# A change to a kernel

A Trainium2 kernel in raw Bass. Each change is traced through the code before it is run; then its result is given, and at the end why.

## The inputs

From the reference program:

~~~python
kernel_name = 'mk_cond_resid_d1_seqx_r4_1c5ae6'
~~~

The reference program's inputs, by name, type and shape:

~~~text
x: float32 [128, 64, 256]
cond_1024: float32 [128, 256]
L0_cond_w_q: float32 [256, 256]
L0_cond_b_q: float32 [256]
L0_cond_w_k: float32 [256, 256]
L0_cond_b_k: float32 [256]
L0_cond_w_v: float32 [256, 256]
L0_cond_b_v: float32 [256]
L0_cond_w_o: float32 [256, 256]
L0_cond_b_o: float32 [256]
L0_cond_w_f1: float32 [256, 1024]
L0_cond_b_f1: float32 [1024]
L0_cond_w_f2: float32 [1024, 256]
L0_cond_b_f2: float32 [256]
L0_cond_w_ada: float32 [256, 1536]
L0_cond_b_ada: float32 [1536]
~~~

## The kernel

This version passes the check below. Parts that the changes do not touch are left out, as marked.

~~~python
import math
from contextlib import ExitStack
import numpy as np
import concourse.bass as bass
from concourse import mybir
F32 = mybir.dt.float32
BF16 = mybir.dt.bfloat16
F16 = mybir.dt.float16
ALU = mybir.AluOpType
ACT = mybir.ActivationFunctionType
AX = mybir.AxisListType
P = 128
# ... lines 13 to 22 left out
def after(eng, sem, count):
    if isinstance(count, int) and count <= 0:
        return
    eng.wait_ge(sem, count)
def build(nc, x, cond, w_q, b_q, w_k, b_k, w_v, b_v, w_o, b_o, w_f1, b_f1, w_f2, b_f2, w_ada, b_ada, out):
    B, S, D = x.shape
# ... lines 29 to 34 left out
    T = B // TB
    HALF = T // 2
    GROUP = 4
# ... lines 38 to 43 left out
    with ExitStack() as ctx:
# ... lines 45 to 48 left out
        def sem(name):
            return ctx.enter_context(nc.semaphore(name))
# ... lines 51 to 53 left out
        x_all = sb("x_all", [P, T, D])
# ... lines 55 to 84 left out
        ident = sb("ident", [P, P])
# ... lines 86 to 129 left out
        diags = [[(b[:, 0:P], b[:, P:2 * P]) for b in pair] for pair in (
# ... lines 131 to 162 left out
            "p (a j d) -> p a j d", a=4, j=2)
        p_t = ps("p_t", [P, 512])
        p_o = ps("p_o", [P, 1024])
        p_oh = p_o[:, :].rearrange("p (b n) -> p b n", b=TB)[:, :, 0:G * VW].rearrange("p b (g n) -> p b g n", n=VW)
        p_oz = ps("p_oz", [P, 512])
        p_qkv = ps("p_qkv", [P, 1024])
        p_s = ps("p_s", [P, 1024])
        s_bank = [p_s[:, 0:512], p_s[:, 512:1024], p_o[:, 0:512], p_o[:, 512:1024]]
        cond_in = sem("cond_in"); wada_in = sem("wada_in"); bada_in = sem("bada_in")
        w1_in = sem("w1_in"); w2_in = sem("w2_in"); b1_in = sem("b1_in")
        wqkv_in = sem("wqkv_in"); rows_in = sem("rows_in")
        x_in = [sem(f"x_in{k}") for k in range(8)]
        ident_made = sem("ident_made"); consts_made = sem("consts_made")
        condT_psum = sem("condT_psum"); condT_made = sem("condT_made")
        ada_psum = sem("ada_psum"); ada_made = sem("ada_made"); scale_plus = sem("scale_plus")
        mod_stored = sem("mod_stored"); ada_stored = sem("ada_stored")
        w1T_psum = sem("w1T_psum"); w1T_made = sem("w1T_made"); b1rep_made = sem("b1rep_made")
        ffw_psum = sem("ffw_psum"); ffw_made = sem("ffw_made"); ff_bias_made = sem("ff_bias_made")
        ones_set = sem("ones_set")
        bn_done = sem("bn_done")
        vec_step = sem("vec_step"); vec_asks = sem("vec_asks"); act_answers = sem("act_answers")
        mod_in = [sem(f"mod_in{k}") for k in range(2)]
        gate_in = [sem(f"gate_in{k}") for k in range(2)]
        ln_half = sem("ln_half"); t_ready = sem("t_ready"); t_squared = sem("t_squared")
        rt_ready = sem("rt_ready"); ln_rows = sem("ln_rows"); ct_ready = sem("ct_ready")
        tT_psum = sem("tT_psum"); tT_ready = sem("tT_ready")
        qkv_psum = sem("qkv_psum"); u_ready = sem("u_ready"); u_squared = sem("u_squared")
        heads_summed = sem("heads_summed"); rows_summed = sem("rows_summed"); roots_ready = sem("roots_ready"); rlim_ready = sem("rlim_ready")
        ln_taken = sem("ln_taken"); y0_ready = sem("y0_ready"); newton = sem("newton"); fac_ready = sem("fac_ready");
        qk_ready = sem("qk_ready"); high_ready = sem("high_ready"); low_ready = sem("low_ready"); again_ready = sem("again_ready"); v_ready = sem("v_ready")
        rows_begun = sem("rows_begun"); qkT_in = [sem(f"qkT_in{k}") for k in range(2)]
        s_psum = sem("s_psum"); p_ready = sem("p_ready")
        attend_begun = sem("attend_begun"); o_psum = sem("o_psum"); rden_ready = sem("rden_ready"); o_ready = sem("o_ready")
        oT_psum = sem("oT_psum"); oT_ready = sem("oT_ready")
        z_psum = sem("z_psum"); zg_ready = sem("zg_ready")
        xg_summed = sem("xg_summed"); z_squared = sem("z_squared"); zg_squared = sem("zg_squared")
        stats_kept = sem("stats_kept")
        late_step = sem("late_step"); late_asks = sem("late_asks"); late_answers = sem("late_answers"); late_made = sem("late_made")
        factors_made = sem("factors_made"); alpha_made = sem("alpha_made"); sums_made = sem("sums_made")
        moment_step = sem("moment_step")
        mod2_in = [sem(f"mod2_in{k}") for k in range(2)]
        gate2_in = [sem(f"gate2_in{k}") for k in range(2)]
        bias_cleared = sem("bias_cleared"); bo_part = sem("bo_part"); bo3_ready = sem("bo3_ready"); bias_part = sem("bias_part")
        xa_ready = sem("xa_ready"); x1_ready = sem("x1_ready"); ln2_half = sem("ln2_half")
        t2_ready = sem("t2_ready"); t2_squared = sem("t2_squared"); rt2_ready = sem("rt2_ready"); ct2_ready = sem("ct2_ready")
        t2s_ready = sem("t2s_ready"); t2T_psum = sem("t2T_psum"); t2T_ready = sem("t2T_ready")
        ff_psum = sem("ff_psum"); qf_ready = sem("qf_ready"); hh_ready = sem("hh_ready"); rh_ready = sem("rh_ready"); ch_ready = sem("ch_ready")
        ff_ready = sem("ff_ready"); fg_ready = sem("fg_ready")
# ... lines 211 to 217 stand in the diff
        EARLY, LATE = slice(0, T - 2 * GROUP), slice(T - 2 * GROUP, T)
        cols = [slice(0, T)]
        def row(k):
            lo, hi = cols[0].start, cols[0].stop
            if k >= 26:
                return bn[:, :, :].rearrange("p t k -> p (t k)")[:, (k - 26) * T + lo:(k - 26) * T + hi]
            return arrays[:, k, lo:hi]
        x_t = x.rearrange("(t b) s d -> (b s) t d", b=TB)
        out_t = out.rearrange("(t b) s d -> (b s) t d", b=TB)
        def bcast(vec, n):
            return vec.rearrange("(a n) -> a n", a=1).broadcast_to([P, n])
        def mod_row(i, b, lo, hi):
            return mod_dram[bass.ds(TB * i + b, 1), lo:hi].broadcast_to([S, hi - lo])
        def pair_row(dram, i, b):
            row_ = dram[bass.ds(i, 1), b, :, :].rearrange("a j n -> a (j n)")
            return row_.broadcast_to([S, row_.shape[-1]])
        L_A, L_B, L_C, L_D, L_E, L_H, L_L, L_G = 0, 1, 2, 3, 4, 5, 6, 7
        FIRST = 8
# ... lines 236 to 241 stand in the diff
        LATE_TANH, LATE_LN = 7, 20
        def run_slots(eng, slot, first, items, slots):
            for s in range(first):
                slot(s // 2, s % 2)
            with eng.Fori(first // 2, items // 2) as h:
                slot(h, 0)
                slot(h, 1)
            for s in range(items, slots):
                slot(s // 2, s % 2)
        def count(n):
            return min(n, T) if isinstance(n, int) else n
        def run_tiles(eng, slot):
            run_slots(eng, slot, FIRST, T, T + L_G)
        def run_pairs(eng, slot, last=M_O):
            for s in range(HALF + last):
                slot(s // TURN, s % TURN)
        def on(h, off, lag, items=T):
            return not isinstance(h, int) or 0 <= 2 * h + off - lag < items
        def at_start(h, off):
            return isinstance(h, int) and h == 0 and off == 0
        def last_tile(h, off, lag):
            return isinstance(h, int) and 2 * h + off - lag == T - 1
        def on2(h, off, lag):
            return not isinstance(h, int) or 0 <= TURN * h + off - lag < HALF
        def on_sum(h, off, lag):
            return not isinstance(h, int) or 0 <= TURN * h + off - lag < HALF - TAIL
        def group_at(h, off, lag):
            if (off - lag) % GROUP or not on2(h, off, lag):
                return None
            return (TURN // GROUP) * h + (off - lag) // GROUP
        def parity(off, lag):
            return ((off - lag) % TURN) // GROUP
        def boundary_stages(eng, step, tt, ts, stt, fused, reciprocal, ask, take, take_rsq):
            sm = lambda k: stats[:, cols[0], k]
            add = lambda dst, a, b, f: step(eng.tensor_tensor(row(dst), a, b, f))
            def moments_of_z():
                step(eng.tensor_scalar(row(W0), sm(0), EPS2, None, ALU.max))
                ask()
                step(eng.tensor_scalar(row(ZMEAN), sm(1), 1.0 / D, None, ALU.mult))
                tt(ZVAR, ZMEAN, ZMEAN, ALU.mult)
                fused(ZVAR, sm(3), 1.0 / D, row(ZVAR), ALU.mult, ALU.subtract)
            def clipped_z():
                take_rsq(W4)
                ts(W4, W4, AM, ALU.mult, 1.0, ALU.min)
                tt(W5, W4, W4, ALU.mult)
                add(W0, row(W5), sm(3), ALU.mult)
                ts(W0, W0, EPS2, ALU.max)
                ask()
# ... lines 290 to 356 left out
        def _(sp):
            sp.dma_start(condr, cond[:, :]).then_inc(cond_in, 16)
            sp.dma_start(wada, w_ada.rearrange("(c p) n -> p c n", p=P)).then_inc(wada_in, 16)
            sp.dma_start(bada, b_ada.rearrange("(a n) -> a n", a=1)).then_inc(bada_in, 16)
            for k in range(8):
                n = T // 8
                sp.dma_start(x_all[:, n * k:n * k + n, :], x_t[:, n * k:n * k + n, :]).then_inc(x_in[k], 16)
            for k, (w, b) in enumerate(((w_q, b_q), (w_k, b_k), (w_v, b_v))):
                sp.dma_start(wqkv[:, :, k * D:k * D + D], w.rearrange("(c p) n -> p c n", p=P)).then_inc(wqkv_in, 16)
                sp.dma_start(bqkv[:, k * D:k * D + D], bcast(b, D)).then_inc(wqkv_in, 16)
            for e in range(2):
                sp.dma_start(wo[:, e, :], w_o.rearrange("(g e d) n -> e g d n", e=2, d=HD)[e]).then_inc(rows_in, 16)
            sp.dma_start(bo_left, b_o.rearrange("(a n) -> a n", a=1).broadcast_to([3, D])).then_inc(rows_in, 16)
            sp.dma_start(b2[:, :], bcast(b_f2, D)).then_inc(rows_in, 16)
            sp.wait_ge(mod_stored, 16)
            def slot(h, off):
                if on(h, off, L_A):
                    i, k = 2 * h + off, off % 2
                    after(sp, t_ready, i - 1)
                    for b in range(TB):
                        sp.dma_start(mod[S * b:S * b + S, k, :], mod_row(i, b, 0, 2 * D)).then_inc(mod_in[k], 16)
                if on(h, off, L_H):
                    i, k = 2 * h + off - L_H, (off - L_H) % 2
                    sp.wait_ge(again_ready, 2 * i + 2)
                    if last_tile(h, off, L_H):
                        sp.wait_ge(s_psum, i)
                    sp.sem_inc(rows_begun, 1)
                    sp.dma_start(qkTs[0 if last_tile(h, off, L_H) else k].rearrange("p a g n -> p (a g) n"),
                                 qk4s[k].rearrange("p a h r d -> p (a h r d)"), transpose=True).then_inc(qkT_in[k], 16)
                if on(h, off, L_H):
                    i, k = 2 * h + off - L_H, (off - L_H) % 2
                    after(sp, zg_ready, i - 1)
                    for b in range(TB):
                        sp.dma_start(gate[S * b:S * b + S, k, :], mod_row(i, b, 2 * D, 3 * D)).then_inc(gate_in[k], 16)
            run_tiles(sp, slot)
            def slot2(h, off):
                if on2(h, off, M_A):
                    i, k = TURN * h + off - M_A, (off - M_A) % 2
                    if i == 1:
                        sp.wait_ge(o_psum, T)
                    after(sp, t2_ready, 2 * (i - 1))
                    for b in range(TB):
                        sp.dma_start(mods2[k][S * b:S * b + S, :, :].rearrange("p j n -> p (j n)"),
                                     pair_row(mod2_dram, i, b)).then_inc(mod2_in[k], 16)
                if on2(h, off, M_Q):
                    i, k = TURN * h + off - M_Q, (off - M_Q) % 2
                    if i == 0:
                        sp.wait_ge(zg_ready, T)
                        sp.wait_ge(u_ready, T)
                    after(sp, fg_ready, 2 * (i - 1))
                    for b in range(TB):
                        sp.dma_start(gates2[k][S * b:S * b + S, :, :].rearrange("p j n -> p (j n)"),
                                     pair_row(gate2_dram, i, b)).then_inc(gate2_in[k], 16)
                if on2(h, off, M_S):
# ... lines 411 to 416 stand in the diff
            sp.wait_ge(ada_stored, 64)
            sp.wait_ge(t_ready, T)
            run_pairs(sp, slot2, M_S)
            sp.wait_ge(out_stored, 16 * HALF)
        @block.gpsimd
        def _(pool):
            pool.memset(ident[:, :], 0.0).then_inc(ident_made, 1)
            pool.wait_ge(ident_made, 1)
            pool.affine_select(out=ident[:, :], in_=ident[:, :], compare_op=ALU.not_equal, fill=1.0,
                               base=0, pattern=[[-1, P]], channel_multiplier=1).then_inc(ident_made, 1)
            pool.memset(c_fac[:, 0:2 * H], -0.5 * AM * QK_UP)
            pool.memset(c_fac[:, 2 * H:3 * H], -0.5 * AM / RATIO)
            pool.memset(c_fac[:, 3 * H:3 * H + 2], -0.5 * AM * RATIO * QK_UP)
            pool.memset(c_fac[:, 3 * H + 2:NF], -0.5 * AM)
            pool.memset(c_lim[:, 0:2], RATIO * QK_UP)
            pool.memset(c_lim[:, 2:3], 1.0)
            pool.memset(c_three[:, :], 3.0)
            pool.memset(c_mhalf[:, :], -0.5)
            pool.memset(c_mone[:, :], -1.0)
            pool.memset(c_tiny[:, :], LN_TINY).then_inc(consts_made, 1)
            pool.memset(ff_bias[:, :], 0.0).then_inc(bias_cleared, 1)
            pool.memset(ones16[:, :], 1.0).then_inc(bias_cleared, 1)
            pool.memset(bo3[:, :], 0.0).then_inc(bias_cleared, 1)
            pool.wait_ge(consts_made, 1)
            pool.memset(v[:, :, :, :], 1.0).then_inc(ones_set, 1)
            def token_root(i, k):
                pool.wait_ge(t_squared, i + 1)
                after(pool, ct_ready, i - 1)
                pool.tensor_tensor(rt[:, k:k + 1], ss_t[:, k:k + 1], c_mhalf[:, 0:1], ALU.pow).then_inc(rt_ready, 1)
            def head_roots(i):
                pool.wait_ge(y0_ready, i + 1)
                pool.wait_ge(rows_summed, i + 1)
                after(pool, roots_ready, i)
                pool.tensor_tensor(nw[:, 0, :], y0[:, :], y0[:, :], ALU.mult).then_inc(newton, 1)
                pool.wait_ge(newton, 4 * i + 1)
                pool.tensor_tensor(nw[:, 1, :], nw[:, 0, :], hs[:, :], ALU.mult).then_inc(newton, 1)
                pool.wait_ge(newton, 4 * i + 2)
                pool.tensor_tensor(nw[:, 2, :], nw[:, 1, :], c_three[:, :], ALU.subtract).then_inc(newton, 1)
                pool.wait_ge(newton, 4 * i + 3)
                pool.tensor_tensor(nw[:, 3, :], nw[:, 2, :], y0[:, :], ALU.mult).then_inc(newton, 1)
                pool.wait_ge(newton, 4 * i + 4)
                after(pool, fac_ready, i)
                pool.tensor_tensor(roots[:, :], nw[:, 3, :], c_fac[:, :], ALU.mult).then_inc(roots_ready, 1)
            def scale_v(i, k):
                pool.wait_ge(fac_ready, i + 1)
                pool.wait_ge(ones_set, 1)
                after(pool, o_psum, i - 1)
                pool.tensor_tensor(v[:, k, :, 0:HD], u[:, k, 2 * D:3 * D].rearrange("p (h d) -> p h d", d=HD),
                                   fac[:, 2 * H:3 * H].unsqueeze(2).broadcast_to([P, H, HD]), ALU.mult).then_inc(v_ready, 1)
            def low_parts(i, k, half):
# ... lines 467 to 470 left out
                low = bass.AP(big.tensor, big.offset + 2 * HD, [[8 * H * HD, P], [4 * H * HD - HD, 2], [4 * HD, H], [1, HD]])
# ... lines 472 to 489 left out
            def keep_stats(i, k):
# ... lines 491 to 493 left out
                pool.tensor_copy(stats[:, bass.ds(i, 1), :].rearrange("p a n -> p (a n)"), st[:, k, :]).then_inc(stats_kept, 1)
# ... lines 495 to 515 left out
            def output_roots(g, q):
                pool.wait_ge(ff_squared, 2 * GROUP * g + 2 * GROUP)
# ... lines 518 to 525 left out
            def scaled_sums(g, q):
                pool.wait_ge(th_ready, g + 1)
                pool.wait_ge(fin_step, FIN_STEPS * g + 5)
                pool.wait_ge(fg_squared, 2 * GROUP * g + 2 * GROUP)
                pool.wait_ge(xf_summed, 2 * GROUP * g + 2 * GROUP)
# ... lines 531 to 537 left out
            def divisor(g):
                f = lambda k: fin[:, k, :]
                xx1 = arrays[:, XX1, bass.ds(2 * GROUP * g, 2 * GROUP)]
# ... lines 541 to 544 left out
            def quotients(g, q):
                f = lambda k: fin[:, k, :]
                omx1 = arrays[:, OMX1, bass.ds(2 * GROUP * g, 2 * GROUP)]
                after(pool, diag_ready, 4 * GROUP * (g - 1))
# ... lines 549 to 555 left out
            def slot2(h, off):
                slots = TURN * h + off
# ... lines 558 to 710 left out
        def _(act):
# ... lines 712 to 714 left out
            for k in range(FC // 2):
                act.wait_ge(w1T_psum, k + 1)
                act.activation(w1T[:, 2 * k:2 * k + 2, :].rearrange("p c n -> p (c n)"),
                               s_bank[2 + k % 2][:, :], ACT.Copy).then_inc(w1T_made, 1)
            act.wait_ge(ada_psum, 1)
            act.activation(ada[:, 0:4 * D], p_qkv[:, :], ACT.Copy).then_inc(ada_made, 1)
            act.activation(ada[:, 4 * D:6 * D], p_oz[:, :], ACT.Copy).then_inc(ada_made, 1)
# ... lines 722 to 746 left out
            act.activation(bb[:, :], p_t[:, 2:3], ACT.Copy).then_inc(ffw_made, 1)
            for m in range(C):
                act.activation(wff[:, m, OUT_COLS], p_s[:, m * 512:m * 512 + D], ACT.Copy).then_inc(ffw_made, 1)
                act.activation(wff[:, m, 3 * P * m:3 * P * m + P], s_bank[2 + m][:, m * P:m * P + P], ACT.Copy).then_inc(ffw_made, 1)
            act.activation(wff[:, 0, 3 * P:4 * P], s_bank[2][:, P:2 * P], ACT.Copy, scale=2.0).then_inc(ffw_made, 1)
            act.activation(bias_left[0:3, OUT_COLS], p_oz[0:3, 0:D], ACT.Copy).then_inc(ffw_made, 1)
            act.activation(bias_left[0:3, :].rearrange("p (b n) -> p b n", n=P)[:, NORM_COLS, :],
                           p_oz[0:3, D:2 * D].rearrange("p (b n) -> p b n", n=P), ACT.Copy, scale=2.0).then_inc(ffw_made, 1)
            def high_parts(i, k, half):
                act.wait_ge(qk_ready, 2 * i + 2)
                after(act, qkT_in[k], 16 * half)
                act.activation(qk4s[k][:, :, :, 0, :], qk[:, :].rearrange("p (a h d) -> p a h d", a=2, d=HD), ACT.Copy).then_inc(high_ready, 1)
            def evac_oT(i):
                act.wait_ge(oT_psum, i + 1)
                after(act, z_psum, i)
                act.activation(oT[:, :, :, :].rearrange("p e b s -> p b e s"), p_oz[:, 0:D].rearrange("p (b e s) -> p b e s", b=TB, e=2),
                               ACT.Copy).then_inc(oT_ready, 1)
            def evac_tT(i, k):
                act.wait_ge(tT_psum, i + 1)
                after(act, qkv_psum, i - 1)
                act.activation(tT[:, k, :, :].rearrange("p c n -> p (c n)"), p_t[:, 0:D], ACT.Copy).then_inc(tT_ready, 1)
# ... lines 768 to 788 left out
            def square_zg(i, k):
                act.wait_ge(zg_ready, i + 1)
                after(act, zg_squared, i)
                act.activation(junk[:, 2, :], g_all[:, bass.ds(i, 1), :].rearrange("p a d -> p (a d)"),
# ... lines 793 to 826 left out
                if on(h, off, L_G):
                    square_zg(2 * h + off - L_G, (off - L_G) % 2)
            run_tiles(act, slot)
            def scale_x(i, j):
                n = 2 * i + j
                if n == LATE.start:
                    act.wait_ge(late_made, 1)
                after(act, x1_ready, n - 1)
                act.activation(xa[:, j, :], x_all[:, bass.ds(n, 1), :].rearrange("p a d -> p (a d)"), ACT.Copy,
                               scale=arrays[:, ALPHA, bass.ds(n, 1)]).then_inc(xa_ready, 1)
            act.wait_ge(alpha_made, 1)
            for j in range(2):
                scale_x(0, j)
            rsq()
            def square_t2(i, j, k):
                n = 2 * i + j
                act.wait_ge(t2_ready, n + 1)
                after(act, rt2_ready, i)
                after(act, t2_squared, n - 1)
                act.activation(junk2[:, 0, j, :], t2[:, k, j, :], ACT.Square, accum_out=ss2[:, j:j + 1]).then_inc(t2_squared, 1)
            def clip_rows(i, j, k):
                act.wait_ge(ct2_ready, i + 1)
                after(act, qf_ready, 2 * (i - 1))
                after(act, t2T_psum, i - 1)
                act.activation(t2s[:, k, j, :], t2[:, k, j, :], ACT.Copy, scale=ct2[:, k, j:j + 1]).then_inc(t2s_ready, 1)
            def evac_t2T(i, k):
                act.wait_ge(t2T_psum, i + 1)
                after(act, ff_psum, 2 * (i - 1))
                act.activation(t2T[:, k, :, :, :].rearrange("p j c n -> p (j c n)"), p_t[:, :], ACT.Copy).then_inc(t2T_ready, 1)
            def square_ff(i, j, q, col):
                n = 2 * i + j
                act.wait_ge(ff_ready, n + 1)
                after(act, ff_squared, n - 1)
                act.activation(junk2[:, 1, j, :], ff[:, j, :], ACT.Square, accum_out=fst[:, q, 0, col + j:col + j + 1]).then_inc(ff_squared, 1)
            def square_fg(i, j, r, q, col):
                n = 2 * i + j
                act.wait_ge(fg_ready, n + 1)
                after(act, fg_squared, n - 1)
                act.activation(junk2[:, 2, j, :], fgs[r][:, j, :], ACT.Square, accum_out=fst[:, q, 1, col + j:col + j + 1]).then_inc(fg_squared, 1)
            def tanh_norm(g):
                act.wait_ge(fin_step, FIN_STEPS * g + 5)
                act.activation(th[:, :], fin[:, 4, :], ACT.Tanh).then_inc(th_ready, 1)
            def diagonals(i, j, k, q, col, g):
                if j == 0:
                    act.wait_ge(al2_ready, g + 1)
                    act.wait_ge(be2_ready, g + 1)
                    after(act, out_psum, i - 1)
                for n, fac2 in enumerate((al2, be2)):
# ... lines 875 to 881 stand in the diff
                    for j in range(2):
                        scale_x(slots - M_A, j)
                if on2(h, off, M_Q):
                    for j in range(2):
                        clip_rows(slots - M_Q, j, (off - M_Q) % 2)
                if on_sum(h, off, M_D):
                    diag_of = ((off - M_D) % 2, parity(off, M_D), 2 * ((off - M_D) % GROUP),
                               (TURN // GROUP) * h + (off - M_D) // GROUP)
                    diagonals(slots - M_D, 0, *diag_of)
                if on2(h, off, M_Q):
                    evac_t2T(slots - M_Q, (off - M_Q) % 2)
                if on_sum(h, off, M_D):
                    diagonals(slots - M_D, 1, *diag_of)
                if on_sum(h, off, M_O):
                    evac_out(slots - M_O, (off - M_O) % 2)
                if on2(h, off, M_A):
                    for j in range(2):
                        square_t2(slots - M_A, j, (off - M_A) % 2)
                if group_at(h, off, M_P) is not None:
                    tanh_norm(group_at(h, off, M_P))
                if slots == LATE_TANH:
                    cols[0] = LATE
                    act.wait_ge(late_asks, 1)
                    act.activation(row(W8), row(W7), ACT.Tanh).then_inc(late_answers, 1)
                if slots == LATE_LN:
                    act.wait_ge(late_asks, 2)
                    act.preload_act_table_set("natural_log_exp_and_others")
                    act.activation(row(W8), row(W7), ACT.Ln).then_inc(late_answers, 1)
                    act.preload_act_table_set("exp_and_others")
                if on2(h, off, M_B):
                    q, col = parity(off, M_B), 2 * ((off - M_B) % GROUP)
                    for j in range(2):
                        square_ff(slots - M_B, j, q, col)
                    for j in range(2):
                        square_fg(slots - M_B, j, (off - M_B) % TURN, q, col)
            act.preload_act_table_set("exp_and_others")
            act.wait_ge(factors_made, 1)
            run_pairs(act, slot2)
        @block.tensor
        def _(pe):
            pe.wait_ge(ident_made, 2)
            pe.wait_ge(cond_in, 16)
            for c in range(C):
                pe.transpose(p_t[:, c * P:c * P + P], condr[:, c * P:c * P + P], ident[:, :])
            pe.wait_ge(b1_in, 16)
            pe.transpose(p_t[:, D:D + FC], b1row, ident[0:FC, 0:FC]).then_inc(condT_psum, 1)
            pe.wait_ge(w1_in, 16)
            for k in range(FC // 2):
                after(pe, w1T_made, k - 1)
                for m in range(4):
                    fc, c = 2 * k + m // 2, m % 2
                    mm = pe.transpose(s_bank[2 + k % 2][:, m * P:m * P + P], w1[:, c, fc * P:fc * P + P], ident[:, :])
# ... lines 934 to 952 left out
            for m in range(C):
                w1Tm = lambda fc: w1T[:, fc, m * P:m * P + P]
                inner_sum(p_s[:, m * 512:m * 512 + D], w1Tm, lambda fc: w2[:, fc, :])
                inner_sum(s_bank[2 + m][:, m * P:D], w1Tm, lambda fc: w1T[:, fc, m * P:D])
# ... lines 957 to 962 left out
            def transpose_t(i):
                pe.wait_ge(t_ready, i + 1)
                after(pe, tT_ready, i)
                for c in range(C):
                    mm = pe.transpose(p_t[:, c * P:c * P + P], t[:, c * P:c * P + P], ident[:, :])
# ... lines 968 to 972 left out
            def transpose_o(i):
                for b in range(TB):
                    mm = pe.transpose(p_oz[:, b * P:b * P + P], o[:, b, :, :].rearrange("p g d -> p (g d)"), ident[:, :])
# ... lines 976 to 1010 left out
                        keys = slice(S * b, S * b + S)
                        for e in range(2):
                            col = 512 * b + g * VW
                            mm = pe.matmul(p_o[S * e:S * e + S, col:col + VW], pT[keys, e, g, :], v[keys, k, 2 * g + e, :],
                                           start=True, stop=True, skip_group_check=True)
                mm.then_inc(o_psum, 1)
            def slot(h, off):
                if isinstance(h, int) and 2 * h + off == 2:
                    pe.wait_ge(ffw_made, 8)
                if on(h, off, L_B):
                    transpose_t(2 * h + off - L_B)
                if on(h, off, L_C):
                    i, k = 2 * h + off - L_C, (off - L_C) % 2
                    qkv(i, k, 0)
                    qkv(i, k, 1)
                if on(h, off, L_L):
                    attend(2 * h + off - L_L, (off - L_L) % 2)
                if on(h, off, L_C):
                    qkv(i, k, 2).then_inc(qkv_psum, 1)
                if on(h, off, L_L):
                    output_waits(2 * h + off - L_L)
                if on(h, off, L_H):
                    scores_wait(2 * h + off - L_H, (off - L_H) % 2, h + (off - L_H) // 2)
                if on(h, off, L_L):
                    transpose_o(2 * h + off - L_L)
                if on(h, off, L_H):
                    scores(2 * h + off - L_H, qkTs[0 if last_tile(h, off, L_H) else (off - L_H) % 2])
                if on(h, off, L_L):
                    project_o(2 * h + off - L_L)
            run_tiles(pe, slot)
            def transpose_t2(i, k):
                pe.wait_ge(t2s_ready, 2 * i + 2)
                after(pe, t2T_ready, i)
                for m in range(4):
                    mm = pe.transpose(p_t[:, m * P:m * P + P], t2s[:, k, m // 2, (m % 2) * P:(m % 2) * P + P], ident[:, :])
                mm.then_inc(t2T_psum, 1)
            def inner_start(i, k):
                after(pe, qf_ready, 2 * (i - 1))
                after(pe, ff_ready, 2 * (i - 1))
                for j in range(2):
                    pe.matmul((p_qkv, p_s)[k][:, 512 * j:512 * j + 512], ones16[:, :], ff_bias[:, :], start=True, stop=False)
            def inner(i, j, k):
                pe.wait_ge(t2T_ready, i + 1)
                for c in range(C):
                    mm = pe.matmul((p_qkv, p_s)[k][:, 512 * j + c * P:512 * j + 512], t2T[:, k, j, c, :], wff[:, c, c * P:2 * D],
                                   start=False, stop=c == C - 1)
                mm.then_inc(ff_psum, 1)
            def add_up(i, j, k, r):
                pe.wait_ge(diag_ready, 4 * i + 2 * j + 2)
# ... lines 1060 to 1069 stand in the diff
            def slot2(h, off):
                slots = TURN * h + off
                if on_sum(h, off, M_O):
                    add_up(slots - M_O, 0, (off - M_O) % 2, (off - M_O) % TURN)
                if on2(h, off, M_Q):
                    i, k = slots - M_Q, (off - M_Q) % 2
                    transpose_t2(i, k)
                if on_sum(h, off, M_O):
                    add_up(slots - M_O, 1, (off - M_O) % 2, (off - M_O) % TURN)
                if on2(h, off, M_Q):
                    inner_start(i, k)
                    for j in range(2):
                        inner(i, j, k)
            pe.wait_ge(ff_bias_made, 1)
            pe.wait_ge(factors_made, 1)
            run_pairs(pe, slot2)
        @block.vector
        def _(dve):
            dve.wait_ge(ident_made, 2)
            dve.wait_ge(condT_psum, 1)
            dve.tensor_copy(condT.rearrange("p c n -> p (c n)"), p_t[:, 0:D]).then_inc(condT_made, 1)
            dve.tensor_copy(b1col, p_t[:, D:D + FC]).then_inc(b1rep_made, 1)
            dve.wait_ge(b1rep_made, 1)
            dve.tensor_copy(b1rep, b1col.unsqueeze(2).broadcast_to([P, FC, P])).then_inc(b1rep_made, 1)
            dve.wait_ge(bada_in, 16)
            for n in (1, 4):
                dve.tensor_scalar(bada[:, n * D:n * D + D], bada[:, n * D:n * D + D], 1.0, None, ALU.add).then_inc(scale_plus, 1)
            n = T // 8
            for k in range(8):
                dve.wait_ge(x_in[k], 16)
                with dve.Fori(n * k // 4, (n * k + n) // 4) as i:
                    for m in range(4):
                        dve.bn_stats(bn[:, bass.ds(4 * i + m, 1), :].rearrange("p a n -> p (a n)"),
                                     x_all[:, bass.ds(4 * i + m, 1), :].rearrange("p a d -> p (a d)")).then_inc(bn_done, 1)
            steps, asks = [0], [0]
            def step(ins):
                ins.then_inc(vec_step, 1)
                steps[0] += 1
                dve.wait_ge(vec_step, steps[0])
            def tt(dst, a, b, f):
                step(dve.tensor_tensor(row(dst), row(a), row(b), f))
            def ts(dst, a, s1, f1_, s2=None, f2_=None):
                if f2_ is None:
                    step(dve.tensor_scalar(row(dst), row(a), s1, None, f1_))
                else:
                    step(dve.tensor_scalar(row(dst), row(a), s1, s2, f1_, f2_))
            def stt(dst, a, s1, b, f1_, f2_):
                step(dve.scalar_tensor_tensor(out=row(dst), in0=row(a), scalar=s1, in1=row(b), op0=f1_, op1=f2_))
# ... lines 1118 to 1133 left out
            def tile_of(big, i):
                return big[:, bass.ds(i, 1), :].rearrange("p a d -> p (a d)")
            def modulate(i, k, half):
                dve.wait_ge(mod_in[k], 32 * half + 32)
                after(dve, t_ready, i)
                dve.scalar_tensor_tensor(out=lnx[:, :], in0=tile_of(x_all, i), scalar=arrays[:, MEAN, bass.ds(i, 1)],
# ... lines 1140 to 1176 left out
            def shift_t(i, k):
# ... lines 1178 to 1180 left out
                dve.scalar_tensor_tensor(out=t[:, :], in0=lnx[:, :], scalar=arrays[:, R1, bass.ds(i, 1)],
# ... lines 1182 to 1210 left out
            def split_bo():
                dve.wait_ge(bias_cleared, 3)
                dve.tensor_scalar(not_first[:, 0:1], ident[:, 0:1], 1.0, None, ALU.subtract).then_inc(bo_part, 1)
                dve.wait_ge(bo_part, 1)
                dve.tensor_tensor(not_first[:, 1:2], not_first[:, 0:1], ident[:, 1:2], ALU.add).then_inc(bo_part, 1)
# ... lines 1216 to 1223 left out
            def gate_z(i, k, half):
# ... lines 1225 to 1229 left out
                dve.scalar_tensor_tensor(out=tile_of(g_all, i), in0=p_oz[:, D:2 * D], scalar=1.0, in1=gate[:, k, :],
                                         op0=ALU.mult, op1=ALU.mult, accum_out=st[:, k, 1:2]).then_inc(zg_ready, 1)
            def dot_x(i, k):
                dve.wait_ge(zg_ready, i + 1)
                after(dve, xg_summed, i)
                dve.scalar_tensor_tensor(out=junk[:, 3, :], in0=tile_of(x_all, i), scalar=1.0, in1=tile_of(g_all, i),
# ... lines 1236 to 1312 left out
            def first_sum(i, j):
                n = 2 * i + j
                dve.wait_ge(xa_ready, n + 1)
                g = tile_of(g_all, n)
                dve.scalar_tensor_tensor(out=g, in0=g, scalar=arrays[:, BETA, bass.ds(n, 1)], in1=xa[:, j, :],
                                         op0=ALU.mult, op1=ALU.add).then_inc(x1_ready, 1)
            def scale_t2(i, j, k, half):
# ... lines 1320 to 1323 left out
                dve.scalar_tensor_tensor(out=lnx2[j][:, :], in0=tile_of(g_all, n), scalar=arrays[:, MEAN1, bass.ds(n, 1)],
# ... lines 1325 to 1333 left out
            def shift_t2(i, j, k):
# ... lines 1335 to 1338 left out
                dve.scalar_tensor_tensor(out=t2[:, k, j, :], in0=lnx2[j][:, :], scalar=arrays[:, R2, bass.ds(n, 1)],
# ... lines 1340 to 1367 left out
            def gate_mlp(i, j, k, r, half):
# ... lines 1369 to 1371 left out
                after(dve, out_psum, i - (TURN - 1))
                dve.tensor_tensor(fgs[r][:, j, :], ff[:, j, :], gates2[k][:, j, :], ALU.mult).then_inc(fg_ready, 1)
            def dot_x1(i, j, r, q, col):
                n = 2 * i + j
                dve.wait_ge(fg_ready, n + 1)
                after(dve, xf_summed, n - 1)
                dve.scalar_tensor_tensor(out=junk[:, j, :], in0=tile_of(g_all, n), scalar=1.0, in1=fgs[r][:, j, :],
                                         op0=ALU.mult, op1=ALU.mult, accum_out=fst[:, q, 2, col + j:col + j + 1]).then_inc(xf_summed, 1)
            def fin_op(g, k, ins):
                ins.then_inc(fin_step, 1)
                dve.wait_ge(fin_step, FIN_STEPS * g + (k + 1))
            def output_norms(g, q):
                dve.wait_ge(rf_ready, g + 1)
                dve.wait_ge(fg_squared, 2 * GROUP * g + 2 * GROUP)
                after(dve, th_ready, g)
                after(dve, ina_ready, g)
                after(dve, be2_ready, g)
                cf, f = fin[:, 0, :], lambda k: fin[:, k, :]
                fin_op(g, 0, dve.tensor_scalar(cf, rf[:, :], AM, 1.0, ALU.mult, ALU.min))
                fin_op(g, 1, dve.tensor_tensor(f(1), cf, cf, ALU.mult))
                fin_op(g, 2, dve.tensor_tensor(f(2), f(1), fst[:, q, 1, :], ALU.mult))
                fin_op(g, 3, dve.tensor_scalar(f(3), f(2), EPS2, None, ALU.add))
            def output_root(g):
                dve.wait_ge(ina_ready, g + 1)
                fin_op(g, 4, dve.tensor_tensor(fin[:, 4, :], fin[:, 3, :], ina[:, :], ALU.mult))
            def output_factors(g, q):
                dve.wait_ge(th_ready, g + 1)
                after(dve, diag_ready, 4 * GROUP * (g - 1))
                cf, f = fin[:, 0, :], lambda k: fin[:, k, :]
                xx1, omx1 = (arrays[:, k, bass.ds(2 * GROUP * g, 2 * GROUP)] for k in (XX1, OMX1))
                dve.wait_ge(xf_summed, 2 * GROUP * g + 2 * GROUP)
                fin_op(g, 5, dve.tensor_tensor(f(5), th[:, :], ina[:, :], ALU.mult))
                fin_op(g, 6, dve.tensor_tensor(f(6), f(5), cf, ALU.mult))
                kap = f(6)
                fin_op(g, 7, dve.tensor_tensor(f(7), kap, kap, ALU.mult))
                fin_op(g, 8, dve.tensor_tensor(f(8), f(7), fst[:, q, 1, :], ALU.mult))
                fin_op(g, 9, dve.scalar_tensor_tensor(out=f(9), in0=kap, scalar=2.0, in1=fst[:, q, 2, :], op0=ALU.mult, op1=ALU.mult))
                fin_op(g, 10, dve.tensor_tensor(f(10), xx1, f(8), ALU.mult))
                fin_op(g, 11, dve.scalar_tensor_tensor(out=f(11), in0=f(9), scalar=1.0, in1=f(10), op0=ALU.add, op1=ALU.add))
                fin_op(g, 12, dve.tensor_scalar(f(12), f(11), EPS, None, ALU.max))
                fin_op(g, 13, dve.reciprocal(f(13), f(12)))
                fin_op(g, 14, dve.scalar_tensor_tensor(out=f(14), in0=f(9), scalar=1.0, in1=f(8), op0=ALU.add, op1=ALU.add))
                dve.tensor_tensor(al2[:, q, :], f(14), f(13), ALU.mult).then_inc(al2_ready, 1)
                dve.tensor_tensor(f(5), omx1, kap, ALU.mult).then_inc(be2_half, 1)
                dve.wait_ge(be2_half, 1)
                dve.tensor_tensor(be2[:, q, :], f(5), f(13), ALU.mult).then_inc(be2_ready, 1)
            def tail_sums(i):
                dve.wait_ge(al2_ready, HALF // GROUP)
                dve.wait_ge(be2_ready, HALF // GROUP)
                q, r, col = (i // GROUP) % 2, i % TURN, 2 * (i % GROUP)
                for j in range(2):
                    n, half_sum = 2 * i + j, 2 * (i - (HALF - TAIL)) + j
                    dve.scalar_tensor_tensor(out=tile_of(g_all, n), in0=tile_of(g_all, n), scalar=al2[:, q, col + j:col + j + 1],
                                             in1=tile_of(x_all, n), op0=ALU.mult, op1=ALU.add).then_inc(tail_half, 1)
# ... lines 1426 to 1435 stand in the diff
                        inner_square(i, j, k)
                    inner_norm(i)
                if on2(h, off, M_A):
                    i, k = slots - M_A, (off - M_A) % 2
                    half = (TURN // 2) * h + (off - M_A) // 2
                    if 2 * i == LATE.start:
                        dve.wait_ge(late_made, 1)
                    for j in range(2):
                        if not at_start(h, off):
                            first_sum(i, j)
                    for j in range(2):
                        if not at_start(h, off):
                            scale_t2(i, j, k, half)
                    for j in range(2):
                        shift_t2(i, j, k)
                if group_at(h, off, M_P) is not None:
                    output_root(group_at(h, off, M_P))
                if on2(h, off, M_B):
                    i, k, r = slots - M_B, (off - M_B) % 2, (off - M_B) % TURN
                    half = (TURN // 2) * h + (off - M_B) // 2
                    q, col = parity(off, M_B), 2 * ((off - M_B) % GROUP)
                    inner_factors(i)
                    for j in range(2):
                        mlp_output(i, j, k)
                    for j in range(2):
                        gate_mlp(i, j, k, r, half)
                    for j in range(2):
                        dot_x1(i, j, r, q, col)
                if group_at(h, off, M_N) is not None:
                    output_norms(group_at(h, off, M_N), parity(off, M_N))
                if group_at(h, off, M_P) == LAST_GROUP:
                    output_factors(group_at(h, off, M_P), parity(off, M_P))
            run_pairs(dve, slot2)
            for i in range(HALF - TAIL, HALF):
                tail_sums(i)
_WEIGHTS = ["w_q", "b_q", "w_k", "b_k", "w_v", "b_v", "w_o", "b_o", "w_f1", "b_f1", "w_f2", "b_f2", "w_ada", "b_ada"]
_INS = ["x", "cond_1024"] + ["L0_cond_" + n for n in _WEIGHTS]
def kernel(**inputs):
    import concourse.bacc as bacc
    from concourse.bass_utils import run_bass_kernel_spmd
    nc = bacc.Bacc("TRN2", target_bir_lowering=False, num_devices=1)
    arrays, args = {}, []
    for name in _INS:
        a = np.ascontiguousarray(inputs[name])
        arrays[f"in_{name}"] = a
        args.append(nc.dram_tensor(f"in_{name}", a.shape, mybir.dt.from_np(a.dtype), kind="ExternalInput").ap())
    out = nc.dram_tensor("out", inputs["x"].shape, F32, kind="ExternalOutput").ap()
    build(nc, *args, out)
    r = run_bass_kernel_spmd(nc, [arrays], core_ids=[0])
    return r.results[0]["out"]
~~~

## The check

Each version is built for the chip and then run in the instruction-level simulator with its race detector on. The run must end, and the outputs must be finite and agree with the reference within bounds. A version can fail by a data race, a semaphore race, a deadlock, NaN or inf, wrong values, a read of memory that it has not written, or a refusal by the build. The simulator fills memory that was never written with NaN and refuses most reads of bytes that still belong to an earlier tile.

## Change 1, to the kernel above

~~~diff
--- before.py
+++ after.py
@@ -211,7 +211,7 @@
         ff_squared = sem("ff_squared"); fg_squared = sem("fg_squared"); xf_summed = sem("xf_summed")
         rf_ready = sem("rf_ready"); fin_step = sem("fin_step"); fac_step = sem("fac_step"); th_ready = sem("th_ready")
         ina_ready = sem("ina_ready"); al2_ready = sem("al2_ready"); be2_ready = sem("be2_ready"); diag_ready = sem("diag_ready")
-        be2_half = sem("be2_half"); out_psum = sem("out_psum"); out_ready = sem("out_ready"); out_stored = sem("out_stored"); tail_half = sem("tail_half"); tail_ready = sem("tail_ready")
+        be2_half = sem("be2_half"); out_psum = sem("out_psum"); out_ready = sem("out_ready"); first_ready = sem("first_ready"); out_stored = sem("out_stored"); tail_half = sem("tail_half"); tail_ready = sem("tail_ready")
         (MEAN, VAR, XX, R1, OMX, ALPHA, BETA, MEAN1, R2, XX1, OMX1, W0, W1_, W2_, W3, W4, W5, W6, W7, W8,
          W9, W10, W11, W12, W13, Y1, ZMEAN, ZVAR, COV, AA, AB2, BB) = range(32)
         VAR1 = Y0 = R1
@@ -236,6 +236,8 @@
         M_A, M_Q, M_B, M_N, M_P, M_F, M_D, M_O, M_S = 0, 1, 2, 6, 7, 8, 9, 10, 11
         TURN = 8
         TAIL = 3
+        M_X = M_O + 1
+        ADDED = HALF - 2 * GROUP
         FIN_STEPS = 5
         FAC_STEPS = 12
         LAST_GROUP = HALF // GROUP - 1
@@ -411,6 +413,7 @@
                     i = TURN * h + off - M_S
                     if on_sum(h, off, M_S):
                         sp.wait_ge(out_ready, i + 1)
+                        sp.wait_ge(first_ready, min(i + 1, ADDED))
                     else:
                         sp.wait_ge(tail_ready, 2 * (i - (HALF - TAIL)) + 2)
                     sp.dma_start(out_t[:, bass.ds(2 * i, 2), :], x_all[:, bass.ds(2 * i, 2), :]).then_inc(out_stored, 16)
@@ -875,7 +878,12 @@
                     act.activation(diags[k][j][n], ident[:, :], ACT.Copy, scale=fac2[:, q, col + j:col + j + 1]).then_inc(diag_ready, 1)
             def evac_out(i, k):
                 act.wait_ge(out_psum, i + 1)
-                act.activation(x_all[:, bass.ds(2 * i, 2), :].rearrange("p a d -> p (a d)"), s_bank[2 + k][:, :], ACT.Copy).then_inc(out_ready, 1)
+                if i < ADDED:
+                    act.activation(x_all[:, bass.ds(2 * i + 1, 1), :].rearrange("p a d -> p (a d)"), s_bank[2 + k][:, D:2 * D],
+                                   ACT.Copy).then_inc(out_ready, 1)
+                else:
+                    act.activation(x_all[:, bass.ds(2 * i, 2), :].rearrange("p a d -> p (a d)"), s_bank[2 + k][:, :],
+                                   ACT.Copy).then_inc(out_ready, 1)
             def slot2(h, off):
                 slots = TURN * h + off
                 if on2(h, off, M_A) and not at_start(h, off):
@@ -1060,10 +1068,13 @@
                 if j == 0:
                     pe.wait_ge(fg_ready, 2 * i + 2)
                     after(pe, out_ready, i - 1)
+                    after(pe, first_ready, min(i - 1, ADDED))
                 acc = s_bank[2 + k][:, j * D:j * D + D]
                 xt, x1 = (big[:, bass.ds(2 * i + j, 1), :].rearrange("p a d -> p (a d)") for big in (x_all, g_all))
-                pe.matmul(acc, ident[:, :], xt, start=True, stop=False)
-                pe.matmul(acc, diags[k][j][0], x1, start=False, stop=False)
+                without_x = j == 0 and i < ADDED
+                if not without_x:
+                    pe.matmul(acc, ident[:, :], xt, start=True, stop=False)
+                pe.matmul(acc, diags[k][j][0], x1, start=without_x, stop=False)
                 mm = pe.matmul(acc, diags[k][j][1], fgs[r][:, j, :], start=False, stop=True)
                 if j == 1:
                     mm.then_inc(out_psum, 1)
@@ -1426,10 +1437,17 @@
                     dve.wait_ge(tail_half, half_sum + 1)
                     dve.scalar_tensor_tensor(out=tile_of(x_all, n), in0=fgs[r][:, j, :], scalar=be2[:, q, col + j:col + j + 1],
                                              in1=tile_of(g_all, n), op0=ALU.mult, op1=ALU.add).then_inc(tail_ready, 1)
+            def add_first(h, off):
+                i, k = TURN * h + off - M_X, (off - M_X) % 2
+                if 0 <= i < ADDED:
+                    dve.wait_ge(out_psum, i + 1)
+                    dve.tensor_tensor(tile_of(x_all, 2 * i), s_bank[2 + k][:, 0:D], tile_of(x_all, 2 * i),
+                                      ALU.add).then_inc(first_ready, 1)
             def slot2(h, off):
                 slots = TURN * h + off
                 if on2(h, off, M_Q):
                     clip_t2(slots - M_Q, (off - M_Q) % 2)
+                add_first(h, off)
                 if on2(h, off, M_B):
                     i, k = slots - M_B, (off - M_B) % 2
                     for j in range(2):
~~~

### Trace

1. Hunks in order.
- Semaphore `first_ready` is added.
- `M_X = 11` and `ADDED = HALF - 8` are added.
- SP's store also waits `first_ready >= min(i + 1, ADDED)`.
- ACT's `evac_out` for `i < ADDED` reads only `s_bank[2 + k][:, D:2 * D]` and writes only x_all tile 2i+1.
- PE's `add_up` waits `first_ready` at j = 0 and, for j = 0 with `i < ADDED`, skips the identity matmul and starts on `diags[k][j][0]`.
- DVE gains `add_first`, which adds `s_bank[2 + k][:, 0:D]` into x_all tile 2i. It is called after `clip_t2` in each slot.

2. Names and trips. `run_pairs` is a Python loop, so `h` and `i` are integers and `min(...)` and `if 0 <= i < ADDED` are legal. DVE runs slots 0 to HALF+9. `add_first` needs i = 0 at slot 11 and i = HALF-9 at slot HALF+2, so all ADDED increments are issued. `M_X` is set in `build` before the engine bodies. The printed semaphores come to about 132 with the new one, against the 256 on the core, of which some are reserved.

3. Operands. `s_bank[2]` and `s_bank[3]` are the two 512-column fp32 halves of `p_o`, one bank each. The new `tensor_tensor` has one PSUM input and one SBUF input, with output onto the same SBUF bytes as in1. The Trainium skill allows VectorE one PSUM tensor input. Output and in1 coincide exactly, and with two tensor inputs there is no two-port split, so the in-place form is an ordinary elementwise pass.

4. Accumulation bits. For i = 0, k = 0, the j = 0 group is now `diags[0][0][0]` with start=True, then `diags[0][0][1]` with stop=True. The j = 1 group starts later with the identity matmul. Its start clears bits over the whole bank, but not data, and the j = 0 group has no matmul left. Columns 0:256 keep their sum. For i >= ADDED, `without_x` is False and the old three matmuls stand.

5. Values. Tile 2i becomes (diag0·x1 + diag1·fg) + x in place of x + diag0·x1 + diag1·fg. Only rounding order differs. Tile 2i+1 still receives x through PE. For i >= ADDED, ACT copies both halves and DVE adds nothing, so x is neither dropped nor doubled. At the border, i = HALF-9 takes the new path in all three engines and i = HALF-8 the old one.

6. Is the bank overwritten before both readers finish? `add_up(i, 0)` waits `out_ready >= i - 1` and `first_ready >= min(i - 1, ADDED)`. For i = 2 both are 1, so the evacuation and add of i = 0 in bank 2 are done. For i = HALF-7, same bank as HALF-9, the count is HALF-8 = ADDED, the full count. For i = HALF-6 the cap keeps the wait at ADDED. Each count has one incrementing engine, in order.

7. Does anyone still use x_all tile 2i when DVE writes it? PE no longer reads it here. ACT's `scale_x` read it, and DVE's `first_sum` waited `xa_ready, n + 1` ten slots earlier (the first pair is scaled before the loop, with its `first_sum` in left-out lines; `clip_t2` comes after that as well). `dot_x` is DVE's own. ACT writes only tile 2i+1. The store waits `out_ready` and `first_ready`, which cover both tiles. The tail tiles are i >= HALF-3, disjoint.

8. Deadlock. DVE slot i+11 waits for `out_psum >= i + 1`, produced in PE slot i+10. That PE slot needs diagonals from ACT slot i+9, `first_ready` for i-2 from DVE slot i+9, and `t2s_ready` for pair i+9. The last comes from ACT slot i+10 after `ct2_ready`, whose DVE `clip_t2(i+9)` is in DVE slot i+10. All of these precede DVE slot i+11. SP slot i+11 issues the modulation load for i+11 before its `M_S` wait, and DVE needs that load after `add_first`. `gate_mlp` at slot i+2 waits `out_psum` for pair i-8, newer than `add_first`'s i-9, but that wait already existed. No cycle appears.

9. Can ACT and DVE be in one bank together? ACT reads columns 256:512 and DVE columns 0:256 of the same bank, each after `out_psum >= i + 1`, with no direct wait between them. The Trainium skill's PSUM page says a ScalarE read and a VectorE read of one bank and quadrant collide on the chip even at disjoint columns, so this needs an indirect order.

10. Indirect order, middle trip. ACT slot i+10 runs `evac_out(i)` and then `square_t2(i+10)`. DVE slot i+11 runs `clip_t2(i+10)` before `add_first(i)`. The rows' root needs `t2_squared`, and `clip_t2` needs that root. The body of `clip_t2` and the Pool root are left out, but the names `t2_squared`, `rt2_ready` and `ct2_ready` fit that chain. If so, the evacuation is complete before the add for every i <= HALF-11.

11. Last trips. For i = HALF-10, ACT slot HALF has no `square_t2`, because `on2(..., M_A)` is false, and DVE slot HALF+1 has no `clip_t2`. The last DVE waits before it lie in slot HALF: `clip_t2(HALF-1)` rests on ACT slot HALF-1, and the `M_B` work on `ff_psum` of pair HALF-2. Neither printed chain reaches `evac_out(HALF-10)`. For i = HALF-9 the same holds. These two pairs leave two reads of one bank unordered in the printed lines. No byte is shared and neither access writes PSUM, so no value can change by order. Whether the detector counts two reads of one bank as a conflict is not shown.

12. DVE neighbours. `add_first` follows `clip_t2`, which writes clip factors, and precedes reads of `p_qkv`/`p_s`, other banks. PE meanwhile writes the other `s_bank` half, pair i+1. No same-engine read-after-write arises.

13. Weighing. Waits, counts, borders, bits and values all close. The riskiest new access is the DVE read of `s_bank[2 + k][:, 0:D]`. Its overwrite is closed by `after(pe, first_ready, min(i - 1, ADDED))`, and its meeting with ACT's read is probably ordered through `clip_t2` except in the last two pairs. Those remain a pure read against read. A pass is forecast, with a bank conflict as the main alternative.

Verdict before the run: it passes the check (chance of passing: 57 in 100).

### Result

The version failed with a data race.

~~~text
PsumBankConflict: PSUM bank conflict (core 0): DVE READ(p_o) and the earlier Activation READ(p_o) both use PSUM bank 1, partitions 0-31, and nothing orders them: the earlier instruction is Activation instruction #1149 and engine DVE is only synchronized with Activation instructions through #1143.
Prior Instruction I-3261 : ACT Activation wait:S[out_psum]>=23 out=[dt.float32@x_all_set+11520:[[16384, 128], [1, 256]]] in=[dt.float32@p_o_set+256:[[1024, 128], [1, 256]], 0, 1, 0] func=ActivationFunctionType.Copy  update:S[out_ready]++1
Current Instruction I-11162 : DVE TensorTensor wait:S[out_psum]>=23 out=[dt.float32@x_all_set+11264:[[16384, 128], [1, 256]]] in=[dt.float32@p_o_set:[[1024, 128], [1, 256]], dt.float32@x_all_set+11264:[[16384, 128], [1, 256]]] op=AluOpType.add  update:S[first_ready]++1
~~~

## Trying a fix

Step 11 found it. `out_psum>=23` means i = 22, its HALF-10 with HALF = 32. ACT #1149 is `evac_out(22)`; DVE, synchronized through #1143, runs `add_first(22)` on p_o bank 1. DVE must wait for `out_ready` at `i + 1`, which also covers pair 23.

~~~diff
--- before.py
+++ after.py
@@ -1442,4 +1442,5 @@
                 if 0 <= i < ADDED:
                     dve.wait_ge(out_psum, i + 1)
+                    dve.wait_ge(out_ready, i + 1)
                     dve.tensor_tensor(tile_of(x_all, 2 * i), s_bank[2 + k][:, 0:D], tile_of(x_all, 2 * i),
                                       ALU.add).then_inc(first_ready, 1)
~~~

ACT alone raises `out_ready`, once per pair in order, so `i + 1` means `evac_out(i)` has finished before DVE reads its bank. PE's `first_ready` wait still protects the later overwrite. The new risk is a deadlock, but `evac_out(i)` sits in ACT slot i+10 and its printed needs come from DVE slots up to i+10, before `add_first` in slot i+11. A fault in left-out lines is the smaller remaining risk; a pass is likely. Chance of passing: 90 in 100.

The patched version passed the check.

The run confirms that waiting for `out_ready` at `i + 1` removes the reported conflict and ends without a deadlock; the patched version was not run on a chip. The patch cures the fault, for pair HALF-9 too, and keeps the split. It gives up only the overlap of ACT's and DVE's reads of one pair's bank. The kept `out_psum` wait is redundant, since `evac_out` waits for it before raising `out_ready`.

## Why change 1 failed

The rule comes from the message and the Trainium skill's PSUM page alike: two engines in one bank and quadrant collide, read against read and at disjoint columns included. A chip would be harmed if the reads overlap in time (not run): a collision error and mostly wrong data in the readers. Before the change only ACT evacuated these sums, and PE waited for `out_ready` before it reused the bank.

The trace in hindsight. Step 11 found the very pair and then set it aside with "No byte is shared and neither access writes PSUM, so no value can change by order". Its first half holds, but its conclusion does not stand by the page step 9 had just cited, which says that colliding readers mostly get wrong data, ScalarE-read with VectorE-read at disjoint columns included. The doubt about what the detector counts was allowed to outweigh a stated hardware rule. The check names a data race among its failures, and the result shows that a PSUM bank conflict is counted as one.

Step 13 repeated the error as "a pure read against read" and forecast a pass on it. Its "Waits, counts, borders, bits and values all close" was false for the waits.

Step 7 has a slip that did not matter: `first_sum` for pair i runs in DVE slot i and `add_first` in slot i+11, so the wait lies eleven slots earlier, not ten.

Step 10's order for earlier pairs is likely right, since the first report falls on pair 22, where `square_t2` and `clip_t2` have run out. The printed waits in `evac_out` and `add_first`, both on `out_psum, i + 1`, together with step 11's finding that no printed chain orders the last two pairs, were enough to forecast a data race.

To carry over. When a change splits the evacuation of one PSUM bank between ScalarE and VectorE and both read the same quadrants, look for a wait, or a chain of waits, that orders one read before the other on every trip, the drain trips included. Disjoint columns and the absence of writes do not excuse a missing one.
